# A change to a kernel

A Trainium2 kernel in raw Bass for eight cores. Each change is traced through the code before it is run; then its result is given, and at the end why.

## The inputs

From the reference program:

~~~python
kernel_name = 'mk_seq_preln_d1_jaxref_2048_332231'
def setup_inputs(seed: int = 0):
    np.random.seed(seed)
    _w = jnp.asarray
    def _L0_attn_setup():
        import jax, jax.numpy as jnp
        import numpy as np
        B, S, QD = (2, 4096, 2048)
        H, D = (32, 64)
        INNER = H * D
        key = jax.random.key(seed)
        ks = jax.random.split(key, 6)
        scale = 1.0 / np.sqrt(QD)
        return {'hidden_states': jax.random.normal(ks[0], (B, S, QD), dtype=jnp.float32), 'Wq': jax.random.normal(ks[1], (QD, INNER), dtype=jnp.float32) * scale, 'Wk': jax.random.normal(ks[2], (QD, INNER), dtype=jnp.float32) * scale, 'Wv': jax.random.normal(ks[3], (QD, INNER), dtype=jnp.float32) * scale, 'Wo': jax.random.normal(ks[4], (INNER, QD), dtype=jnp.float32) * (1.0 / np.sqrt(INNER)), 'bo': jax.random.normal(ks[5], (QD,), dtype=jnp.float32) * 0.01}
    _L0_attn_in = _L0_attn_setup()
    def _L0_ffn_setup():
        import jax, jax.numpy as jnp
        import numpy as np
        E, TOP_K, D, H = (8, 2, 2048, 1408)
        B, S = (2, 2048)
        key = jax.random.key(seed)
        ks = jax.random.split(key, 8)
        x = jax.random.normal(ks[0], (B, S, D), dtype=jnp.float32)
        gate_w = jax.random.normal(ks[1], (E, D), dtype=jnp.float32) * (1.0 / np.sqrt(D))
        gate_b = jax.random.normal(ks[2], (E,), dtype=jnp.float32) * 0.01
        bias = jnp.zeros((E,), dtype=jnp.float32)
        w1 = jax.random.normal(ks[3], (E, H, D), dtype=jnp.float32) * (1.0 / np.sqrt(D))
        b1 = jax.random.normal(ks[4], (E, H), dtype=jnp.float32) * 0.01
        w2 = jax.random.normal(ks[5], (E, D, H), dtype=jnp.float32) * (1.0 / np.sqrt(H))
        b2 = jax.random.normal(ks[6], (E, D), dtype=jnp.float32) * 0.01
        return {'x': x, 'gate_w': gate_w, 'gate_b': gate_b, 'bias': bias, 'w1': w1, 'b1': b1, 'w2': w2, 'b2': b2}
    _L0_ffn_in = _L0_ffn_setup()
    _d = {
        "L0_attn_hidden_states": _L0_attn_in["hidden_states"],
        "L0_attn_Wq": _L0_attn_in["Wq"],
        "L0_attn_Wk": _L0_attn_in["Wk"],
        "L0_attn_Wv": _L0_attn_in["Wv"],
        "L0_attn_Wo": _L0_attn_in["Wo"],
        "L0_attn_bo": _L0_attn_in["bo"],
        "L0_ffn_gate_w": _L0_ffn_in["gate_w"],
        "L0_ffn_gate_b": _L0_ffn_in["gate_b"],
        "L0_ffn_bias": _L0_ffn_in["bias"],
        "L0_ffn_w1": _L0_ffn_in["w1"],
        "L0_ffn_b1": _L0_ffn_in["b1"],
        "L0_ffn_w2": _L0_ffn_in["w2"],
        "L0_ffn_b2": _L0_ffn_in["b2"],
    }
    _x0 = _d["L0_attn_hidden_states"]
    _d["L0_attn_hidden_states"] = jax.random.normal(jax.random.fold_in(jax.random.key(seed), 1), (1, 8192, 2048), dtype=_x0.dtype)
    del _x0
    return _d
~~~

## The kernel

This version passes the check below. Parts that the changes do not touch are left out, as marked.

~~~python
import contextlib
import numpy as np
import ml_dtypes
import concourse.bass as bass
import concourse.mybir as mybir
from concourse.bass_utils import run_bass_kernel_spmd
F32 = mybir.dt.float32
BF16 = mybir.dt.bfloat16
I32 = mybir.dt.int32
U32 = mybir.dt.uint32
AF = mybir.ActivationFunctionType
ALU = mybir.AluOpType
AX = mybir.AxisListType
NCORES = 8
TOK = 1024
NTT = TOK // 128
D = 2048
NDT = D // 128
NPAIR = 16
FF = 1408
NHT = 11
NE = 8
KV_TOK = 8192
NKT = KV_TOK // 128
NG = NKT // 4
NB = 2 * NTT + NE - 1
EPS = 1e-5
FC = [(0, 512), (512, 1024), (1024, 1408)]
HG = [(0, 4), (4, 8), (8, 11)]
FAR = 1000000.0
def build_nc():
    nc = bass.Bass("TRN2", target_bir_lowering=False,
                   dynamic_dma_scratch_size=16384)
    def din(name, shape, dt=F32):
        return nc.dram_tensor(name, shape, dt, kind="ExternalInput").ap()
    def dtmp(name, shape, dt=BF16):
        return nc.dram_tensor(name, shape, dt, kind="Internal").ap()
    xr = din("xr", [KV_TOK, D])
    xt = din("xt", [NKT, 128, D])
# ... lines 40 to 52 left out
    cf32 = din("cf32", [128, 162])
    out = nc.dram_tensor("out", [TOK, D], F32, kind="ExternalOutput").ap()
# ... lines 55 to 60 left out
    xnt = dtmp("xnt", [128, NDT, TOK])
    xn2 = dtmp("xn2", [TOK, D])
    meand = dtmp("meand", [NG, 512], F32)
    rstdd = dtmp("rstdd", [2, 512], F32)
    RW = nc.alloc_sbuf_tensor("RW", [128, 65536], BF16)
    RX = nc.alloc_sbuf_tensor("RX", [128, 16384], BF16)
    RM = nc.alloc_sbuf_tensor("RM", [128, 10272], F32)
    RB = nc.alloc_sbuf_tensor("RB", [128, 1024], F32)
    cb = nc.alloc_sbuf_tensor("cb", [128, 512], BF16)
    cf = nc.alloc_sbuf_tensor("cf", [128, 162], F32)
    gw = nc.alloc_sbuf_tensor("gw", [128, NDT * NE], BF16)
    mv = nc.alloc_sbuf_tensor("mv", [128, 2 * NKT], F32)
    rstd = nc.alloc_sbuf_tensor("rstd", [128, NKT], F32)
    st = nc.alloc_sbuf_tensor("st", [128, 24], F32)
    ve = nc.alloc_sbuf_tensor("ve", [128, 8], F32)
    sd = nc.alloc_sbuf_tensor("sd", [128, 8], F32)
    gbb = nc.alloc_sbuf_tensor("gbb", [128, 16], F32)
    PS = nc.alloc_psum_tensor("PS", [128, 4096], F32)
    def bank(b, n=512):
        return PS[:, 512 * b:512 * b + n]
    def bank16(b):
        return PS[:].bitcast(BF16)[:, 1024 * b:1024 * b + 1024]
# ... lines 83 to 85 left out
    ones = cb[:, 384:512]
# ... lines 87 to 90 left out
    rm16 = RM[:].bitcast(BF16)
    def wspace(s, n=8192):
        return RW[:, 8192 * s:8192 * s + n]
    def xc_slot(n):
        return RX[:, 2048 * (n % 8):2048 * (n % 8) + 2048]
    def row_slot(r):
        return RM[:, 1024 * (r % 3):1024 * (r % 3) + 1024]
    def xt_slot(r):
        return RM[:, 3072 + 1024 * (r % 3):3072 + 1024 * (r % 3) + 1024]
    def k_slot(q, t):
        o = 12288 + 512 * (4 * (q % 2) + t)
        return rm16[:, o:o + 512]
    def v_slot(q, t):
        o = 12288 + 4096 + 520 * (4 * (q % 2) + t)
        return rm16[:, o:o + 520]
    v_all = rm16[:, 16384:16384 + 4160]
    def bc(i):
        return RB[:, 512 * i:512 * i + 512]
    def xnT(dt):
        return RW[:, 1024 * dt:1024 * dt + 1024]
    def wq_pair(p):
        return RW[:, 16384 + 2048 * p:16384 + 2048 * p + 2048]
    def wo_pair(p):
        o = 49152 + 2048 * p if p < 8 else 16384 + 2048 * (p - 8)
        return RW[:, o:o + 2048]
    def attnT(p):
        return RX[:, 1024 * p:1024 * p + 1024]
    def x1_tile(t):
        if t < 2:
            return RM[:, 2048 * t:2048 * t + 2048]
        rwf = RW[:].bitcast(F32)
        if t < 6:
            return rwf[:, 2048 * (t - 2):2048 * (t - 2) + 2048]
        return rwf[:, 16384 + 2048 * (t - 6):16384 + 2048 * (t - 6) + 2048]
# ... lines 125 to 127 left out
    def qT(p):
        return rm16[:, 16384 + 1024 * (p % 2):16384 + 1024 * (p % 2) + 1024]
    dn = RM[:, 9216:10240]
    def xn2_t(t):
        return rm16[:, 12288 + 2048 * (t % 2):12288 + 2048 * (t % 2) + 2048]
    def xn2T_t(t):
        return rm16[:, 16384 + 2048 * (t % 2):16384 + 2048 * (t % 2) + 2048]
# ... lines 135 to 171 left out
    def xg(b):
        return RX[:, 6144 + 2048 * (b % 2):6144 + 2048 * (b % 2) + 2048]
    def xTb(b):
        return RX[:, 10240 + 2048 * (b % 2):10240 + 2048 * (b % 2) + 2048]
    def ybuf(b):
        return RM[:, 2048 * (b % 2):2048 * (b % 2) + 2048]
# ... lines 178 to 183 left out
    def sem(name):
        return ctx.enter_context(nc.semaphore(name))
    const_in = sem("const_in")
# ... lines 187 to 192 left out
    row_in = [sem("row_in%d" % i) for i in range(3)]
    xt_in = [sem("xt_in%d" % i) for i in range(3)]
    mean_out = sem("mean_out")
    bc_in = [sem("bc_in%d" % i) for i in range(2)]
    xnt_out = sem("xnt_out")
    xnt_in = sem("xnt_in")
# ... lines 199 to 215 left out
    stats_done = sem("stats_done")
    ve_rdy = sem("ve_rdy")
    sd_rdy = sem("sd_rdy")
    rstd_rdy = sem("rstd_rdy")
    sub_done = sem("sub_done")
    proj_mm = sem("proj_mm")
    proj_evac = sem("proj_evac")
# ... lines 223 to 227 left out
    den_rdy = sem("den_rdy")
# ... lines 229 to 262 left out
    NI = NG * 32
    def bc_count(g, i):
        if g < 2:
            return g + 1
        return 2 + (g - i) // 2
    def sync_program(E):
        E.dma_start(out=cb[:], in_=cbf).then_inc(const_in, 16)
        E.dma_start(out=cf[:], in_=cf32).then_inc(const_in, 16)
        E.dma_start(out=gbb[:, 0:NE], in_=gate_b.to_broadcast([128, NE])).then_inc(const_in, 16)
        E.dma_start(out=gbb[:, NE:2 * NE], in_=bias_e.to_broadcast([128, NE])).then_inc(const_in, 16)
        for g in range(NG):
            def xt_piece(r):
                if r >= 3:
                    E.wait_ge(sub_done, r - 2)
                E.dma_start(out=xt_slot(r), in_=xt[r // 2, :, 1024 * (r % 2):1024 * (r % 2) + 1024]
                            ).then_inc(xt_in[r % 3], 16)
            for r in range(8 * g, 8 * g + 8):
                if r >= 3:
                    E.wait_ge(stats_done, r - 2)
                n = r // 2
                E.dma_start(out=row_slot(r), in_=xr[128 * n:128 * n + 128,
                                                    1024 * (r % 2):1024 * (r % 2) + 1024]
                            ).then_inc(row_in[r % 3], 16)
            for r in range(8 * g, 8 * g + 3):
                xt_piece(r)
            E.wait_ge(rstd_rdy, g + 1)
            mcol = mv[:].rearrange("p (n two) -> p n two", two=2)[:, 4 * g:4 * g + 4, 0]
            with nc.allow_non_contiguous_dma(reason="512 means"):
                E.dma_start(out=meand[g].rearrange("(t p) -> p t", p=128),
                            in_=mcol).then_inc(mean_out, 16)
                if g < 2:
                    E.dma_start(out=rstdd[g].rearrange("(t p) -> p t", p=128),
                                in_=rstd[:, 4 * g:4 * g + 4]).then_inc(mean_out, 16)
            E.wait_ge(mean_out, 16 * (2 * (g + 1) if g < 2 else g + 3))
            if 1 <= g < 4:
                E.wait_ge(sub_done, 8 if g == 1 else 16)
            elif g >= 4:
                E.wait_ge(sub_done, 8 * (g - 1))
            i = 0 if g < 2 else g % 2
            E.dma_start(out=bc(i), in_=meand[g:g + 1, :].to_broadcast([128, 512])
                        ).then_inc(bc_in[i], 16)
            if g < 2:
                E.dma_start(out=bc(1), in_=rstdd[g:g + 1, :].to_broadcast([128, 512])
                            ).then_inc(bc_in[1], 16)
            for r in range(8 * g + 3, 8 * g + 8):
                xt_piece(r)
            if g < 2:
                for n in range(4 * g, 4 * g + 4):
                    E.wait_ge(sub_done, 2 * n + 2)
                    E.dma_start(out=xnt[:, :, 128 * n:128 * n + 128],
                                in_=xc_slot(n).rearrange("p (dt k) -> p dt k", dt=NDT)
                                ).then_inc(xnt_out, 16)
        last = 32 * (NG - 1)
        E.wait_ge(xnt_out, 16 * NTT)
        E.wait_ge(proj_mm, last + 8)
        E.dma_start(out=RW[:, 0:16384].rearrange("p (dt k) -> p dt k", dt=NDT),
                    in_=xnt).then_inc(xnt_in, 16)
        E.wait_ge(wq_cast, 16 * 4)
        for s in range(4):
            E.wait_ge(proj_mm, last + 4 * (s + 3))
            E.dma_start(out=wspace(2 + s).rearrange("p (a k) -> p a k", a=4),
                        in_=wqb[4 * s:4 * s + 4].rearrange("a p k -> p a k")
                        ).then_inc(wq_in[s], 16)
        E.wait_ge(wo_cast, 16 * 4)
        E.wait_ge(proj_mm, NI)
        for s in range(2):
            E.dma_start(out=wspace(6 + s).rearrange("p (a k) -> p a k", a=4),
                        in_=wob[512 * s:512 * s + 512, :].rearrange("(a p) k -> p a k", p=128)
                        ).then_inc(wo_in[s], 16)
        E.wait_ge(sub_done, 2 * NKT)
        E.dma_start(out=bo_bc, in_=bo.to_broadcast([128, D])).then_inc(bo_in, 16)
        for t in range(2):
            E.dma_start(out=x1_tile(t), in_=xr[128 * t:128 * t + 128, :]).then_inc(x1_in[t], 16)
        E.wait_ge(q_mm, 8)
        for s in range(2):
# ... lines 338 to 341 left out
        for t in range(2, NTT):
            E.dma_start(out=x1_tile(t), in_=xr[128 * t:128 * t + 128, :]).then_inc(x1_in[t], 16)
        E.wait_ge(we_cast, 16 * 48)
        E.dma_start(out=w1p[2], in_=w1b[2][0:128, :]).then_inc(we_first[2], 16)
        for t in range(NTT - 1):
            E.wait_ge(ln2_nat, t + 1)
            E.dma_start(out=xn2[128 * t:128 * t + 128, :], in_=xn2_t(t)).then_inc(xn2_out[t % 2], 16)
            E.dma_start(out=out[128 * t:128 * t + 128, :], in_=x1_tile(t)).then_inc(out_head if t < 2 else out_init, 16)
        E.wait_ge(wo_mm, 4 * NTT)
        E.dma_start(out=w1p[0], in_=w1b[0][0:128, :]).then_inc(we_first[0], 16)
        t = NTT - 1
        E.wait_ge(ln2_nat, t + 1)
        E.dma_start(out=xn2[128 * t:128 * t + 128, :], in_=xn2_t(t)).then_inc(xn2_out[t % 2], 16)
        E.dma_start(out=w1p[1], in_=w1b[1][0:128, :]).then_inc(we_first[1], 16)
        E.wait_ge(bb_cast, 32)
        E.wait_ge(xb_rdy, NTT)
        E.dma_start(out=b1_bc, in_=b1b[0:1, :].to_broadcast([128, FF])).then_inc(b_first, 16)
        E.dma_start(out=b2_bc, in_=b2b[0:1, :].to_broadcast([128, D])).then_inc(b_first, 16)
        for i in range(3):
            E.dma_start(out=w2p[i], in_=w2b[i][0:128, :]).then_inc(we_first[3 + i], 16)
        E.dma_start(out=out[128 * t:128 * t + 128, :], in_=x1_tile(t)).then_inc(out_init, 16)
# ... lines 363 to 365 left out
    def gpsimd_program(E):
# ... lines 367 to 373 left out
        E.dma_start(out=gw[:], in_=gwt).then_inc(gw_in, 16)
        E.dma_start(out=b1b, in_=b1).then_inc(bb_cast, 16)
        E.dma_start(out=b2b, in_=b2).then_inc(bb_cast, 16)
        m = 0
        def pace():
            E.wait_ge(proj_mm, 32 + (15 * m) // 2)
# ... lines 380 to 408 left out
        def gather(b):
            E.indirect_dma_start(
                out=xg(b), out_offset=None, in_=xn2,
                in_offset=bass.IndirectOffsetOnAxis(ap=idx[:, b:b + 1], axis=0),
                bounds_check=last_tok, oob_is_err=False).then_inc(xg_in[b % 2], 16)
        def load(dst, table, ix, b, bound, s):
            E.indirect_dma_start(
                out=dst, out_offset=None, in_=table,
                in_offset=bass.IndirectOffsetOnAxis(ap=ix[:, b:b + 1], axis=0),
                bounds_check=bound, oob_is_err=False).then_inc(s, 16)
# ... lines 419 to 421 left out
        for b in range(NB):
# ... lines 423 to 431 left out
            if b + 2 < NB:
                E.wait_ge(xT_mm, 2 * b + 4 if b + 1 < NB else 0)
                gather(b + 2)
            E.wait_ge(yt_done, 4 * b + 4)
            if b + 1 < NB:
                load(b2_bc, b2b, bidx, b + 1, last_exp, b2_in)
            if b == 0:
                E.wait_ge(out_head, 16 * 2)
                E.wait_ge(out_init, 16 * (NTT - 2))
            else:
                E.wait_ge(y_out, 16 * b)
# ... lines 443 to 447 left out
    def vector_program(E):
        done = [0]
        def step(ins):
            ins.then_inc(dve_self, 1)
            done[0] += 1
            E.wait_ge(dve_self, done[0])
        def stats_group(g):
            for t in range(4):
                n = 4 * g + t
                for h in range(2):
                    r = 2 * n + h
                    E.wait_ge(row_in[r % 3], 16 * (r // 3 + 1))
                    E.bn_stats(st[:, 12 * h:12 * h + 6], row_slot(r)[:, 0:512])
                    E.bn_stats(st[:, 12 * h + 6:12 * h + 12],
                               row_slot(r)[:, 512:1024]).then_inc(stats_done, 1)
                E.wait_ge(stats_done, 2 * n + 2)
                step(E.bn_aggr(mv[:, 2 * n:2 * n + 2], st[:, 0:24]))
            var = mv[:].rearrange("p (n two) -> p n two", two=2)[:, 4 * g:4 * g + 4, 1]
            E.tensor_scalar_add(ve[:, 0:4], var, EPS).then_inc(ve_rdy, 1)
            E.wait_ge(sd_rdy, g + 1)
            E.reciprocal(rstd[:, 4 * g:4 * g + 4], sd[:, 0:4]).then_inc(rstd_rdy, 1)
        def sub_group(g):
            if g >= 2:
                E.wait_ge(proj_mm, 32 * (g - 1))
            i = 0 if g < 2 else g % 2
            E.wait_ge(bc_in[i], 16 * bc_count(g, i))
            if g < 2:
                E.wait_ge(bc_in[1], 16 * bc_count(g, 1))
            for t in range(4):
                n = 4 * g + t
                mean = bc(i)[:, 128 * t:128 * t + 128].unsqueeze(1).to_broadcast([128, 8, 128])
                for h in range(2):
                    r = 2 * n + h
                    E.wait_ge(xt_in[r % 3], 16 * (r // 3 + 1))
                    src = xt_slot(r).rearrange("p (dt k) -> p dt k", dt=8)
                    dst = xc_slot(n)[:, 1024 * h:1024 * h + 1024].rearrange(
                        "p (dt k) -> p dt k", dt=8)
                    if g < 2:
                        rs = bc(1)[:, 128 * t:128 * t + 128].unsqueeze(1).to_broadcast(
                            [128, 8, 128])
                        step(E.tensor_tensor(src, src, mean, ALU.subtract))
                        E.tensor_tensor(dst, src, rs, ALU.mult).then_inc(sub_done, 1)
                    else:
                        E.tensor_tensor(dst, src, mean, ALU.subtract).then_inc(sub_done, 1)
        E.wait_ge(const_in, 16 * 4)
        step(E.tensor_add(gbb[:, 0:NE], gbb[:, 0:NE], gbb[:, NE:2 * NE]))
        for g in range(NG):
            stats_group(g)
            sub_group(g)
        E.wait_ge(kv_mm, 4 * NG)
        for bk in range(6):
            np_ = 3 if bk < 5 else 1
# ... lines 500 to 504 left out
            E.tensor_tensor(
                ksr[:, 384 * bk:384 * bk + 128 * np_].rearrange("p (a k) -> p a k", k=128),
                mb, acc[:, :, 128:129].to_broadcast([128, np_, 128]),
                ALU.mult).then_inc(kvl_rdy, 1)
        for p in range(NPAIR):
            E.wait_ge(att_mm, p + 1)
            E.tensor_scalar_max(dn, PS[:, 2048:3072], 1e-6).then_inc(den_rdy, 1)
            E.wait_ge(den_inv, p + 1)
            E.tensor_mul(attnT(p), PS[:, 1024:2048], dn).then_inc(att_mul, 1)
        def res_chunk(t, c):
            bk = ((6, 7, 0, 1) if t % 2 == 0 else (2, 3, 4, 5))[c]
            xs = x1_tile(t)[:, 512 * c:512 * c + 512]
            if c == 0:
                E.wait_ge(xb_rdy, t + 1)
            E.wait_ge(wo_mm, 4 * t + c + 1)
            E.tensor_tensor(xs, bank(bk), xs, ALU.add).then_inc(res_add, 1)
            E.wait_ge(res_add, 4 * t + c + 1)
            ins = E.bn_stats(st[:, 6 * c:6 * c + 6], xs)
            if c == 3:
                step(ins)
        def ln2(t):
            step(E.bn_aggr(mv[:, 0:2], st[:, 0:24]))
            E.tensor_scalar_add(ve[:, 4:5], mv[:, 1:2], EPS).then_inc(ln2_ve, 1)
            E.wait_ge(ln2_sd, t + 1)
            if t >= 1:
                E.wait_ge(ln2_nat, t)
            step(E.reciprocal(ve[:, 6:7], sd[:, 4:5]))
            E.scalar_tensor_tensor(ve[:, 7:8], mv[:, 0:1], -1.0, ve[:, 6:7],
                                   ALU.mult, ALU.mult).then_inc(ln2_ab, 1)
        def t2_evac(t):
            a0 = 6 if t % 2 == 0 else 2
            E.wait_ge(t2_mm, 2 * t + 1)
            if t >= 2:
                E.wait_ge(gate_mm, t - 1)
            E.tensor_copy(xn2T_t(t)[:, 0:1024], bank16(a0)).then_inc(t2_dve, 1)
# ... lines 540 to 625 left out
        def xT_out(b):
            for h in range(2):
                E.wait_ge(xT_mm, 2 * b + h + 1)
                if b >= 2:
                    E.wait_ge(w1_mm, 3 * (b - 1))
                E.tensor_copy(xTb(b)[:, 1024 * h:1024 * h + 1024], bank16(h)).then_inc(xT_evac, 1)
        xT_out(0)
        for b in range(NB):
            def bias(c):
                a, z = FC[c]
                if c == 0 and b == 0:
                    E.wait_ge(b_first, 32)
                elif c == 0:
                    E.wait_ge(b1_in, 16 * b)
                E.wait_ge(w1_mm, 3 * b + c + 1)
                if b >= 1:
                    E.wait_ge(silu_done, 3 * (b - 1) + c + 1)
                E.tensor_tensor(zb[:, a:z], bank(c, z - a), b1_bc[:, a:z],
                                ALU.add).then_inc(zb_done, 1)
            def hT_out(c):
                a, z = FC[c]
                E.wait_ge(hT_mm, 3 * b + c + 1)
                if b >= 1 and c == 0:
                    E.wait_ge(w2_mm, 3 * b)
                o = 512 * (c % 2)
                E.tensor_copy(hT[:, a:z], bank16(3)[:, o:o + z - a]).then_inc(hT_evac, 1)
# ... lines 652 to 669 left out
    def scalar_program(E):
        done = [0]
        def step(ins):
            ins.then_inc(act_self, 1)
            done[0] += 1
            E.wait_ge(act_self, done[0])
        def root(g):
            E.wait_ge(ve_rdy, g + 1)
            if g >= 1:
                E.wait_ge(rstd_rdy, g)
            E.activation(sd[:, 0:4], ve[:, 0:4], AF.Sqrt).then_inc(sd_rdy, 1)
        E.wait_ge(vones, 1)
        root(0)
        for i in range(NI):
# ... lines 684 to 686 left out
            if i % 32 == 0:
                E.wait_ge(rstd_rdy, g + 1)
            E.wait_ge(proj_mm, i + 1)
            if q >= 2:
                E.wait_ge(kv_mm, q - 1)
            scale = 1.0 if g < 2 else rstd[:, n:n + 1]
            if c % 2 == 0:
                E.activation(k_slot(q, t), bank(6 + i % 2), AF.Relu,
                             scale=scale).then_inc(proj_evac, 1)
            else:
                E.activation(v_slot(q, t).rearrange("p (a k) -> p a k", k=130)[:, :, 0:128],
                             bank(6 + i % 2).rearrange("p (a k) -> p a k", k=128), AF.Identity,
                             scale=scale).then_inc(proj_evac, 1)
            if i % 32 == 11 and g + 1 < NG:
                root(g + 1)
        def q_out(p):
            o = 3072 if p % 2 == 0 else 0
            E.wait_ge(q_mm, p + 1)
            if p >= 2:
                E.wait_ge(att_mm, p - 1)
            E.activation(qT(p), PS[:, o:o + 1024], AF.Relu).then_inc(q_evac, 1)
        def invert(p):
            E.wait_ge(den_rdy, p + 1)
            step(E.activation(dn, dn, AF.Ln))
            E.activation(dn, dn, AF.Exp, scale=-1.0).then_inc(den_inv, 1)
        E.wait_ge(kv_mm, 4 * NG)
        q_out(0)
        for p in range(1, NPAIR):
# ... lines 715 to 717 left out
        def ln2(t):
            E.wait_ge(ln2_ve, t + 1)
            E.activation(sd[:, 4:5], ve[:, 4:5], AF.Sqrt).then_inc(ln2_sd, 1)
            E.wait_ge(ln2_ab, t + 1)
            if t >= 2:
                E.wait_ge(xn2_out[t % 2], 16 * (t // 2))
                E.wait_ge(t2_mm, 2 * (t - 1))
            E.activation(xn2_t(t), x1_tile(t), AF.Identity, bias=ve[:, 7:8],
                         scale=ve[:, 6:7]).then_inc(ln2_nat, 1)
        def t2_evac(t):
            a1 = 7 if t % 2 == 0 else 3
            E.wait_ge(t2_mm, 2 * t + 2)
            if t >= 2:
                E.wait_ge(gate_mm, t - 1)
            E.copy(xn2T_t(t)[:, 1024:2048], bank16(a1)).then_inc(t2_act, 1)
# ... lines 733 to 739 left out
        for b in range(NB):
# ... lines 741 to 745 left out
            E.wait_ge(yt_done, 4 * b + 4)
            E.activation(ybuf(b), ybuf(b), AF.Copy, scale=gslot[:, b:b + 1]).then_inc(y_rdy, 1)
    def tensor_program(E):
        E.wait_ge(const_in, 16 * 4)
        pend = [None]
        def kv_products(q):
            j = q % 4
            E.wait_ge(proj_evac, 4 * (2 * q + 2))
            for t in range(4):
                for a in range(4):
                    p = 4 * j + a
                    o = 512 * (p // 3) + 129 * (p % 3)
                    ins = E.matmul(PS[:, o:o + 129], k_slot(q, t)[:, 128 * a:128 * a + 128],
                                   v_slot(q, t)[:, 130 * a:130 * a + 129],
                                   start=(q < 4 and t == 0 and p % 3 == 0),
                                   stop=(q >= 4 * NG - 4 and t == 3), skip_group_check=True)
            ins.then_inc(kv_mm, 1)
        for i in range(NI):
            g, c, t = i // 32, (i // 4) % 8, i % 4
            n = 4 * g + t
            if c == 0:
                E.wait_ge(sub_done, 2 * n + 2)
            if g == 0 and t == 0:
                E.wait_ge(w_in[c], 16)
            if i >= 2:
                E.wait_ge(proj_evac, i - 1)
            for dt in range(NDT):
                ins = E.matmul(bank(6 + i % 2), xc_slot(n)[:, 128 * dt:128 * dt + 128],
                               wspace(c)[:, 512 * dt:512 * dt + 512],
                               start=(dt == 0), stop=(dt == NDT - 1))
            ins.then_inc(proj_mm, 1)
            if c % 2 == 0 and t == 0 and i > 0:
                kv_products(i // 8 - 1)
        kv_products(4 * NG - 1)
        def q_proj(p):
            o = 6 if p % 2 == 0 else 0
            if p == 0:
                E.wait_ge(proj_evac, NI)
                E.wait_ge(xnt_in, 16)
            if p == 1:
                E.wait_ge(kvl_rdy, 2)
            if p % 4 == 0:
                E.wait_ge(wq_in[p // 4], 16)
            if p >= 2:
                E.wait_ge(q_evac, p - 1)
            for dt in range(NDT):
                for c in range(2):
                    ins = E.matmul(bank(o + c), wq_pair(p)[:, 128 * dt:128 * dt + 128],
                                   xnT(dt)[:, 512 * c:512 * c + 512],
                                   start=(dt == 0), stop=(dt == NDT - 1))
            ins.then_inc(q_mm, 1)
        def attend(p):
            E.wait_ge(q_evac, p + 1)
            if p == 0:
                E.wait_ge(kvl_rdy, 6)
            else:
                E.wait_ge(att_mul, p)
            for c in range(2):
                E.matmul(bank(4 + c), ksr[:, 128 * p:128 * p + 128],
                         qT(p)[:, 512 * c:512 * c + 512], start=True, stop=True)
            for c in range(2):
                ins = E.matmul(bank(2 + c), kvl[:, 128 * p:128 * p + 128],
                               qT(p)[:, 512 * c:512 * c + 512], start=True, stop=True)
            ins.then_inc(att_mm, 1)
# ... lines 810 to 814 left out
        def out_proj(t, c):
# ... lines 816 to 818 left out
            if t >= 2:
                E.wait_ge(res_add, 4 * (t - 2) + c + 1)
                if c < 2:
                    E.wait_ge(t2_dve if c == 0 else t2_act, t - 1)
                if c == 2:
                    E.wait_ge(gate_rd, t - 1)
# ... lines 825 to 833 left out
        def transpose2(t):
            a0 = 6 if t % 2 == 0 else 2
            E.wait_ge(ln2_nat, t + 1)
            E.wait_ge(res_add, 4 * t + 2)
            for h in range(2):
                for u in range(8):
                    d0 = 1024 * h + 128 * u
                    ins = E.transpose(bank16(a0 + h)[:, 128 * u:128 * u + 128],
                                      xn2_t(t)[:, d0:d0 + 128], ident)
                ins.then_inc(t2_mm, 1)
        def gate(t):
            a2 = 0 if t % 2 == 0 else 4
            E.wait_ge(t2_dve, t + 1)
            E.wait_ge(t2_act, t + 1)
            E.wait_ge(res_add, 4 * t + 3)
            if t == 0:
                E.wait_ge(gw_in, 16)
            for dt in range(NDT):
                ins = E.matmul(bank(a2, NE), xn2T_t(t)[:, 128 * dt:128 * dt + 128],
                               gw[:, 8 * dt:8 * dt + 8], start=(dt == 0), stop=(dt == NDT - 1))
            ins.then_inc(gate_mm, 1)
# ... lines 855 to 865 left out
        E.matmul(bank(0, 64), ltri, mk, start=True, stop=False, skip_group_check=True)
# ... lines 867 to 878 left out
        def xT(b):
            E.wait_ge(xg_in[b % 2], 16 * (b // 2 + 1))
            if b == 0:
                E.wait_ge(rank_rd, 1)
            else:
                E.wait_ge(zb_done, 3 * (b - 1) + 2)
            for h in range(2):
                for u in range(8):
                    d0 = 1024 * h + 128 * u
                    ins = E.transpose(bank16(h)[:, 128 * u:128 * u + 128],
                                      xg(b)[:, d0:d0 + 128], ident)
                ins.then_inc(xT_mm, 1)
# ... lines 891 to 907 left out
            def h_turn(c):
                a, z = FC[c]
                E.wait_ge(silu_done, 3 * b + c + 1)
                if b >= 1 or c >= 1:
                    E.wait_ge(hT_evac, 3 * b + c)
                o = 512 * (c % 2)
                for u in range((z - a) // 128):
                    ins = E.transpose(bank16(3)[:, o + 128 * u:o + 128 * u + 128],
                                      hrow[:, a + 128 * u:a + 128 * u + 128], ident)
                ins.then_inc(hT_mm, 1)
# ... lines 918 to 946 left out
        def _(E):
            sync_program(E)
        @block.gpsimd
        def _(E):
            gpsimd_program(E)
        @block.vector
        def _(E):
            vector_program(E)
        @block.scalar
        def _(E):
            scalar_program(E)
        @block.tensor
        def _(E):
            tensor_program(E)
    return nc
_NC_CACHE = []
def kernel(L0_attn_hidden_states, L0_attn_Wq, L0_attn_Wk, L0_attn_Wv,
           L0_attn_Wo, L0_attn_bo, L0_ffn_gate_w, L0_ffn_gate_b, L0_ffn_bias,
           L0_ffn_w1, L0_ffn_b1, L0_ffn_w2, L0_ffn_b2):
    def f32(a):
        return np.asarray(a, dtype=np.float32)
    def flat(a):
        return np.ascontiguousarray(a)
    x = f32(L0_attn_hidden_states).reshape(KV_TOK, D)
    def by_chunk(w):
        return flat(w.reshape(NDT, 128, 4, 512).transpose(2, 1, 0, 3).reshape(4, 128, NDT * 512))
# ... lines 973 to 984 left out
    cf32 = np.zeros((128, 162), dtype=np.float32)
# ... lines 986 to 989 left out
    if not _NC_CACHE:
# ... lines 991 to 1005 left out
    for c in range(NCORES):
        own = np.concatenate([x[TOK * c:TOK * c + TOK], x[:TOK * c], x[TOK * c + TOK:]], axis=0)
        m = dict(common)
        m["xr"] = own
# ... lines 1010 to 1016 left out
~~~

## The check

Each version is built for the chip and then run in the instruction-level simulator with its race detector on. The run must end, and the outputs must be finite and agree with the reference within bounds. A version can fail by a data race, a semaphore race, a deadlock, NaN or inf, wrong values, a read of memory that it has not written, or a refusal by the build. The simulator fills memory that was never written with NaN and refuses most reads of bytes that still belong to an earlier tile.

## Change 1, to the kernel above

~~~diff
--- before.py
+++ after.py
@@ -35,7 +35,7 @@
         return nc.dram_tensor(name, shape, dt, kind="ExternalInput").ap()
     def dtmp(name, shape, dt=BF16):
         return nc.dram_tensor(name, shape, dt, kind="Internal").ap()
-    xr = din("xr", [KV_TOK, D])
+    xr = din("xr", [TOK, D])
     xt = din("xt", [NKT, 128, D])
     wk = din("wk", [4, 128, NDT * 512])
     wv = din("wv", [4, 128, NDT * 512])
@@ -58,10 +58,8 @@
     w2b = [dtmp("w2b_%d" % g, [NE * 128, (b - a) * D]) for g, (a, b) in enumerate(HG)]
     b1b = dtmp("b1b", [NE, FF])
     b2b = dtmp("b2b", [NE, D])
-    xnt = dtmp("xnt", [128, NDT, TOK])
+    xct = dtmp("xct", [NTT, 128, D])
     xn2 = dtmp("xn2", [TOK, D])
-    meand = dtmp("meand", [NG, 512], F32)
-    rstdd = dtmp("rstdd", [2, 512], F32)
     RW = nc.alloc_sbuf_tensor("RW", [128, 65536], BF16)
     RX = nc.alloc_sbuf_tensor("RX", [128, 16384], BF16)
     RM = nc.alloc_sbuf_tensor("RM", [128, 10272], F32)
@@ -69,7 +67,8 @@
     cb = nc.alloc_sbuf_tensor("cb", [128, 512], BF16)
     cf = nc.alloc_sbuf_tensor("cf", [128, 162], F32)
     gw = nc.alloc_sbuf_tensor("gw", [128, NDT * NE], BF16)
-    mv = nc.alloc_sbuf_tensor("mv", [128, 2 * NKT], F32)
+    std = nc.alloc_sbuf_tensor("std", [128, NKT], F32)
+    mv = nc.alloc_sbuf_tensor("mv", [128, 2], F32)
     rstd = nc.alloc_sbuf_tensor("rstd", [128, NKT], F32)
     st = nc.alloc_sbuf_tensor("st", [128, 24], F32)
     ve = nc.alloc_sbuf_tensor("ve", [128, 8], F32)
@@ -88,15 +87,23 @@
     pcol = cf[:, 128:129]
     pcol1 = cf[:, 129:130]
     ttrow = cf[:, 130:146]
+    eps_c = cf[:, 146:147]
+    teps_c = cf[:, 147:148]
     rm16 = RM[:].bitcast(BF16)
     def wspace(s, n=8192):
         return RW[:, 8192 * s:8192 * s + n]
     def xc_slot(n):
         return RX[:, 2048 * (n % 8):2048 * (n % 8) + 2048]
-    def row_slot(r):
-        return RM[:, 1024 * (r % 3):1024 * (r % 3) + 1024]
-    def xt_slot(r):
-        return RM[:, 3072 + 1024 * (r % 3):3072 + 1024 * (r % 3) + 1024]
+    def xt_slot(n):
+        return RM[:, 2048 * (n % 2):2048 * (n % 2) + 2048]
+    def mean_bc(n):
+        return RM[:, 4096 + 128 * (n % 2):4096 + 128 * (n % 2) + 128]
+    xsum = RM[:, 4352:4480]
+    qsum = RM[:, 4480:4608]
+    def xpart(k):
+        return rm16[:, 9216 + 128 * k:9216 + 128 * k + 128]
+    def qpart(k):
+        return rm16[:, 9600 + 128 * k:9600 + 128 * k + 128]
     def k_slot(q, t):
         o = 12288 + 512 * (4 * (q % 2) + t)
         return rm16[:, o:o + 512]
@@ -104,10 +111,10 @@
         o = 12288 + 4096 + 520 * (4 * (q % 2) + t)
         return rm16[:, o:o + 520]
     v_all = rm16[:, 16384:16384 + 4160]
-    def bc(i):
-        return RB[:, 512 * i:512 * i + 512]
-    def xnT(dt):
-        return RW[:, 1024 * dt:1024 * dt + 1024]
+    thr = RB[:, 0:1024]
+    def xcT(dt, c):
+        return RW[:, 0:16384].rearrange("p (t k) -> p t k", t=NTT)[
+            :, 4 * c:4 * c + 4, 128 * dt:128 * dt + 128]
     def wq_pair(p):
         return RW[:, 16384 + 2048 * p:16384 + 2048 * p + 2048]
     def wo_pair(p):
@@ -190,12 +197,9 @@
     wq_cast = sem("wq_cast")
     wo_cast = sem("wo_cast")
     we_cast = sem("we_cast")
-    row_in = [sem("row_in%d" % i) for i in range(3)]
-    xt_in = [sem("xt_in%d" % i) for i in range(3)]
-    mean_out = sem("mean_out")
-    bc_in = [sem("bc_in%d" % i) for i in range(2)]
-    xnt_out = sem("xnt_out")
-    xnt_in = sem("xnt_in")
+    xt_in = [sem("xt_in%d" % i) for i in range(2)]
+    xct_out = sem("xct_out")
+    xct_in = sem("xct_in")
     wq_in = [sem("wq_in%d" % i) for i in range(4)]
     wo_in = [sem("wo_in%d" % i) for i in range(4)]
     bo_in = sem("bo_in")
@@ -213,13 +217,16 @@
     dve_self = sem("dve_self")
     act_self = sem("act_self")
     vones = sem("vones")
-    stats_done = sem("stats_done")
-    ve_rdy = sem("ve_rdy")
-    sd_rdy = sem("sd_rdy")
+    xpart_rdy = sem("xpart_rdy")
+    qpart_rdy = sem("qpart_rdy")
+    sum_mm = sem("sum_mm")
+    sub_done = sem("sub_done")
+    xc_rdy = sem("xc_rdy")
+    sq_done = sem("sq_done")
+    sq_red = sem("sq_red")
     rstd_rdy = sem("rstd_rdy")
-    sub_done = sem("sub_done")
     proj_mm = sem("proj_mm")
-    proj_evac = sem("proj_evac")
+    bank_evac = sem("bank_evac")
     kv_mm = sem("kv_mm")
     kvl_rdy = sem("kvl_rdy")
     q_mm = sem("q_mm")
@@ -261,62 +268,40 @@
     yt_done = sem("yt_done")
     y_rdy = sem("y_rdy")
     NI = NG * 32
-    def bc_count(g, i):
-        if g < 2:
-            return g + 1
-        return 2 + (g - i) // 2
+    sums_before = [(0, None), (1, 0)]
+    sums_after = {0: (2, 1), 1: (3, 2), 2: (None, 3),
+                  5: (4, None), 11: (5, 4), 18: (6, 5), 24: (7, 6)}
+    for g in range(1, NG):
+        for j in range(4):
+            n = 4 * (g + 1) + j
+            if n <= NKT:
+                sums_after[32 * g + 8 * j] = (n if n < NKT else None, n - 1)
+    sums_at = sorted(sums_after)
+    def turn(i):
+        return i + len(sums_before) + sum(1 for k in sums_at if k < i)
+    mean_use, std_use = {}, {}
+    for k, (m, v) in enumerate(sums_before):
+        mean_use[m], std_use[v] = k + 1, k + 1
+    for i in sums_at:
+        m, v = sums_after[i]
+        mean_use[m], std_use[v] = turn(i) + 2, turn(i) + 2
     def sync_program(E):
         E.dma_start(out=cb[:], in_=cbf).then_inc(const_in, 16)
         E.dma_start(out=cf[:], in_=cf32).then_inc(const_in, 16)
         E.dma_start(out=gbb[:, 0:NE], in_=gate_b.to_broadcast([128, NE])).then_inc(const_in, 16)
         E.dma_start(out=gbb[:, NE:2 * NE], in_=bias_e.to_broadcast([128, NE])).then_inc(const_in, 16)
-        for g in range(NG):
-            def xt_piece(r):
-                if r >= 3:
-                    E.wait_ge(sub_done, r - 2)
-                E.dma_start(out=xt_slot(r), in_=xt[r // 2, :, 1024 * (r % 2):1024 * (r % 2) + 1024]
-                            ).then_inc(xt_in[r % 3], 16)
-            for r in range(8 * g, 8 * g + 8):
-                if r >= 3:
-                    E.wait_ge(stats_done, r - 2)
-                n = r // 2
-                E.dma_start(out=row_slot(r), in_=xr[128 * n:128 * n + 128,
-                                                    1024 * (r % 2):1024 * (r % 2) + 1024]
-                            ).then_inc(row_in[r % 3], 16)
-            for r in range(8 * g, 8 * g + 3):
-                xt_piece(r)
-            E.wait_ge(rstd_rdy, g + 1)
-            mcol = mv[:].rearrange("p (n two) -> p n two", two=2)[:, 4 * g:4 * g + 4, 0]
-            with nc.allow_non_contiguous_dma(reason="512 means"):
-                E.dma_start(out=meand[g].rearrange("(t p) -> p t", p=128),
-                            in_=mcol).then_inc(mean_out, 16)
-                if g < 2:
-                    E.dma_start(out=rstdd[g].rearrange("(t p) -> p t", p=128),
-                                in_=rstd[:, 4 * g:4 * g + 4]).then_inc(mean_out, 16)
-            E.wait_ge(mean_out, 16 * (2 * (g + 1) if g < 2 else g + 3))
-            if 1 <= g < 4:
-                E.wait_ge(sub_done, 8 if g == 1 else 16)
-            elif g >= 4:
-                E.wait_ge(sub_done, 8 * (g - 1))
-            i = 0 if g < 2 else g % 2
-            E.dma_start(out=bc(i), in_=meand[g:g + 1, :].to_broadcast([128, 512])
-                        ).then_inc(bc_in[i], 16)
-            if g < 2:
-                E.dma_start(out=bc(1), in_=rstdd[g:g + 1, :].to_broadcast([128, 512])
-                            ).then_inc(bc_in[1], 16)
-            for r in range(8 * g + 3, 8 * g + 8):
-                xt_piece(r)
-            if g < 2:
-                for n in range(4 * g, 4 * g + 4):
-                    E.wait_ge(sub_done, 2 * n + 2)
-                    E.dma_start(out=xnt[:, :, 128 * n:128 * n + 128],
-                                in_=xc_slot(n).rearrange("p (dt k) -> p dt k", dt=NDT)
-                                ).then_inc(xnt_out, 16)
+        for n in range(NKT):
+            if n >= 2:
+                if n - 2 < NTT:
+                    E.wait_ge(xc_rdy, 2 * (n - 2) + 2)
+                    E.dma_start(out=xct[n - 2], in_=xc_slot(n - 2)).then_inc(xct_out, 16)
+                E.wait_ge(sq_red, n - 1)
+            E.dma_start(out=xt_slot(n), in_=xt[n]).then_inc(xt_in[n % 2], 16)
         last = 32 * (NG - 1)
-        E.wait_ge(xnt_out, 16 * NTT)
+        E.wait_ge(xct_out, 16 * NTT)
         E.wait_ge(proj_mm, last + 8)
-        E.dma_start(out=RW[:, 0:16384].rearrange("p (dt k) -> p dt k", dt=NDT),
-                    in_=xnt).then_inc(xnt_in, 16)
+        E.dma_start(out=RW[:, 0:16384].rearrange("p (t k) -> p t k", t=NTT),
+                    in_=xct.rearrange("t p k -> p t k")).then_inc(xct_in, 16)
         E.wait_ge(wq_cast, 16 * 4)
         for s in range(4):
             E.wait_ge(proj_mm, last + 4 * (s + 3))
@@ -329,7 +314,8 @@
             E.dma_start(out=wspace(6 + s).rearrange("p (a k) -> p a k", a=4),
                         in_=wob[512 * s:512 * s + 512, :].rearrange("(a p) k -> p a k", p=128)
                         ).then_inc(wo_in[s], 16)
-        E.wait_ge(sub_done, 2 * NKT)
+        E.wait_ge(sq_red, NKT)
+        E.wait_ge(rstd_rdy, NKT)
         E.dma_start(out=bo_bc, in_=bo.to_broadcast([128, D])).then_inc(bo_in, 16)
         for t in range(2):
             E.dma_start(out=x1_tile(t), in_=xr[128 * t:128 * t + 128, :]).then_inc(x1_in[t], 16)
@@ -451,49 +437,36 @@
             ins.then_inc(dve_self, 1)
             done[0] += 1
             E.wait_ge(dve_self, done[0])
-        def stats_group(g):
-            for t in range(4):
-                n = 4 * g + t
-                for h in range(2):
-                    r = 2 * n + h
-                    E.wait_ge(row_in[r % 3], 16 * (r // 3 + 1))
-                    E.bn_stats(st[:, 12 * h:12 * h + 6], row_slot(r)[:, 0:512])
-                    E.bn_stats(st[:, 12 * h + 6:12 * h + 12],
-                               row_slot(r)[:, 512:1024]).then_inc(stats_done, 1)
-                E.wait_ge(stats_done, 2 * n + 2)
-                step(E.bn_aggr(mv[:, 2 * n:2 * n + 2], st[:, 0:24]))
-            var = mv[:].rearrange("p (n two) -> p n two", two=2)[:, 4 * g:4 * g + 4, 1]
-            E.tensor_scalar_add(ve[:, 0:4], var, EPS).then_inc(ve_rdy, 1)
-            E.wait_ge(sd_rdy, g + 1)
-            E.reciprocal(rstd[:, 4 * g:4 * g + 4], sd[:, 0:4]).then_inc(rstd_rdy, 1)
-        def sub_group(g):
-            if g >= 2:
-                E.wait_ge(proj_mm, 32 * (g - 1))
-            i = 0 if g < 2 else g % 2
-            E.wait_ge(bc_in[i], 16 * bc_count(g, i))
-            if g < 2:
-                E.wait_ge(bc_in[1], 16 * bc_count(g, 1))
-            for t in range(4):
-                n = 4 * g + t
-                mean = bc(i)[:, 128 * t:128 * t + 128].unsqueeze(1).to_broadcast([128, 8, 128])
-                for h in range(2):
-                    r = 2 * n + h
-                    E.wait_ge(xt_in[r % 3], 16 * (r // 3 + 1))
-                    src = xt_slot(r).rearrange("p (dt k) -> p dt k", dt=8)
-                    dst = xc_slot(n)[:, 1024 * h:1024 * h + 1024].rearrange(
-                        "p (dt k) -> p dt k", dt=8)
-                    if g < 2:
-                        rs = bc(1)[:, 128 * t:128 * t + 128].unsqueeze(1).to_broadcast(
-                            [128, 8, 128])
-                        step(E.tensor_tensor(src, src, mean, ALU.subtract))
-                        E.tensor_tensor(dst, src, rs, ALU.mult).then_inc(sub_done, 1)
-                    else:
-                        E.tensor_tensor(dst, src, mean, ALU.subtract).then_inc(sub_done, 1)
+        def in_parts(total, part, rdy):
+            step(E.tensor_copy(part(0), total))
+            step(E.tensor_sub(total, total, part(0)))
+            step(E.tensor_copy(part(1), total))
+            step(E.tensor_sub(total, total, part(1)))
+            E.tensor_copy(part(2), total).then_inc(rdy, 1)
+        def sum_x(n):
+            E.wait_ge(xt_in[n % 2], 16 * (n // 2 + 1))
+            step(E.reduce_sum(xsum, xt_slot(n).rearrange("p (dt k) -> p k dt", dt=NDT), axis=AX.X))
+            in_parts(xsum, xpart, xpart_rdy)
         E.wait_ge(const_in, 16 * 4)
         step(E.tensor_add(gbb[:, 0:NE], gbb[:, 0:NE], gbb[:, NE:2 * NE]))
-        for g in range(NG):
-            stats_group(g)
-            sub_group(g)
+        sum_x(0)
+        for n in range(NKT):
+            if n >= 1:
+                E.wait_ge(bank_evac, std_use[n - 1])
+                E.reciprocal(rstd[:, n - 1:n], std[:, n - 1:n]).then_inc(rstd_rdy, 1)
+            E.wait_ge(bank_evac, mean_use[n])
+            xv = xt_slot(n).rearrange("p (dt k) -> p dt k", dt=NDT)
+            E.tensor_tensor(xv, xv, mean_bc(n).unsqueeze(1).to_broadcast([128, NDT, 128]),
+                            ALU.subtract).then_inc(sub_done, 1)
+            if n + 1 < NKT:
+                sum_x(n + 1)
+            E.wait_ge(sq_done, 2 * n + 2)
+            ins = E.reduce_sum(qsum, xt_slot(n).rearrange("p (dt k) -> p k dt", dt=NDT), axis=AX.X)
+            ins.then_inc(sq_red, 1)
+            E.wait_ge(sq_red, n + 1)
+            in_parts(qsum, qpart, qpart_rdy)
+        E.wait_ge(bank_evac, std_use[NKT - 1])
+        E.reciprocal(rstd[:, NKT - 1:NKT], std[:, NKT - 1:NKT]).then_inc(rstd_rdy, 1)
         E.wait_ge(kv_mm, 4 * NG)
         for bk in range(6):
             np_ = 3 if bk < 5 else 1
@@ -508,7 +481,7 @@
                 ALU.mult).then_inc(kvl_rdy, 1)
         for p in range(NPAIR):
             E.wait_ge(att_mm, p + 1)
-            E.tensor_scalar_max(dn, PS[:, 2048:3072], 1e-6).then_inc(den_rdy, 1)
+            E.tensor_tensor(dn, PS[:, 2048:3072], thr, ALU.max).then_inc(den_rdy, 1)
             E.wait_ge(den_inv, p + 1)
             E.tensor_mul(attnT(p), PS[:, 1024:2048], dn).then_inc(att_mul, 1)
         def res_chunk(t, c):
@@ -673,32 +646,71 @@
             ins.then_inc(act_self, 1)
             done[0] += 1
             E.wait_ge(act_self, done[0])
-        def root(g):
-            E.wait_ge(ve_rdy, g + 1)
-            if g >= 1:
-                E.wait_ge(rstd_rdy, g)
-            E.activation(sd[:, 0:4], ve[:, 0:4], AF.Sqrt).then_inc(sd_rdy, 1)
+        uses = [0]
+        def sums_out(m, v):
+            bk = 6 + uses[0] % 2
+            uses[0] += 1
+            E.wait_ge(sum_mm, sums[0] + 1)
+            sums[0] += 1
+            if m is not None:
+                ins = E.activation(mean_bc(m), bank(bk, 128), AF.Copy, scale=1.0 / D)
+            if v is not None:
+                ins = E.activation(std[:, v:v + 1], bank(bk)[:, 128:129], AF.Sqrt, bias=eps_c,
+                                   scale=1.0 / D)
+                if v < NTT:
+                    ins = E.activation(thr[:, 128 * v:128 * v + 128], bank(bk)[:, 256:384],
+                                       AF.Sqrt, bias=teps_c, scale=1e-12 / D)
+            ins.then_inc(bank_evac, 1)
+        def centred(n, h):
+            if h == 0:
+                E.wait_ge(sub_done, n + 1)
+                if n == NTT:
+                    E.wait_ge(xct_out, 16 * NTT)
+            E.copy(xc_slot(n)[:, 1024 * h:1024 * h + 1024],
+                   xt_slot(n)[:, 1024 * h:1024 * h + 1024]).then_inc(xc_rdy, 1)
+        def squared(n, h):
+            E.wait_ge(xc_rdy, 2 * n + 2)
+            sl = xt_slot(n)[:, 1024 * h:1024 * h + 1024]
+            E.activation(sl, sl, AF.Square).then_inc(sq_done, 1)
+        E.wait_ge(const_in, 16 * 4)
         E.wait_ge(vones, 1)
-        root(0)
+        sums = [0]
+        for m, v in sums_before:
+            sums_out(m, v)
+            for h in range(2):
+                centred(m, h)
+            for h in range(2):
+                squared(m, h)
         for i in range(NI):
             g, c, t = i // 32, (i // 4) % 8, i % 4
             n = 4 * g + t
             q = 4 * g + c // 2
-            if i % 32 == 0:
-                E.wait_ge(rstd_rdy, g + 1)
+            bk = 6 + uses[0] % 2
+            uses[0] += 1
+            if c == 0:
+                E.wait_ge(rstd_rdy, n + 1)
             E.wait_ge(proj_mm, i + 1)
             if q >= 2:
                 E.wait_ge(kv_mm, q - 1)
-            scale = 1.0 if g < 2 else rstd[:, n:n + 1]
             if c % 2 == 0:
-                E.activation(k_slot(q, t), bank(6 + i % 2), AF.Relu,
-                             scale=scale).then_inc(proj_evac, 1)
+                E.activation(k_slot(q, t), bank(bk), AF.Relu,
+                             scale=rstd[:, n:n + 1]).then_inc(bank_evac, 1)
             else:
                 E.activation(v_slot(q, t).rearrange("p (a k) -> p a k", k=130)[:, :, 0:128],
-                             bank(6 + i % 2).rearrange("p (a k) -> p a k", k=128), AF.Identity,
-                             scale=scale).then_inc(proj_evac, 1)
-            if i % 32 == 11 and g + 1 < NG:
-                root(g + 1)
+                             bank(bk).rearrange("p (a k) -> p a k", k=128), AF.Identity,
+                             scale=rstd[:, n:n + 1]).then_inc(bank_evac, 1)
+            if i in sums_after:
+                m, v = sums_after[i]
+                sums_out(m, v)
+                if m is not None and i < 4:
+                    for h in range(2):
+                        centred(m, h)
+                    for h in range(2):
+                        squared(m, h)
+            for d, part in ((2, centred), (3, centred), (4, squared), (5, squared)):
+                m = sums_after[i - d][0] if i - d >= 4 and i - d in sums_after else None
+                if m is not None:
+                    part(m, d % 2)
         def q_out(p):
             o = 3072 if p % 2 == 0 else 0
             E.wait_ge(q_mm, p + 1)
@@ -750,7 +762,7 @@
         pend = [None]
         def kv_products(q):
             j = q % 4
-            E.wait_ge(proj_evac, 4 * (2 * q + 2))
+            E.wait_ge(bank_evac, turn(8 * q + 7) + 1)
             for t in range(4):
                 for a in range(4):
                     p = 4 * j + a
@@ -760,28 +772,57 @@
                                    start=(q < 4 and t == 0 and p % 3 == 0),
                                    stop=(q >= 4 * NG - 4 and t == 3), skip_group_check=True)
             ins.then_inc(kv_mm, 1)
+        uses = [0]
+        def sums(m, v):
+            bk = 6 + uses[0] % 2
+            if uses[0] >= 2:
+                E.wait_ge(bank_evac, uses[0] - 1)
+            uses[0] += 1
+            if m is not None:
+                E.wait_ge(xpart_rdy, m + 1)
+                for k in range(3):
+                    ins = E.matmul(bank(bk, 128), ones, xpart(k), start=(k == 0), stop=(k == 2),
+                                   skip_group_check=True)
+            if v is not None:
+                E.wait_ge(qpart_rdy, v + 1)
+                for k in range(3):
+                    ins = E.matmul(bank(bk)[:, 128:129], qpart(k), ones[:, 0:1],
+                                   start=(m is None and k == 0), stop=(k == 2),
+                                   skip_group_check=True)
+                if v < NTT:
+                    for k in range(3):
+                        ins = E.matmul(bank(bk)[:, 256:384], ones, qpart(k), start=False,
+                                       stop=(k == 2), skip_group_check=True)
+            ins.then_inc(sum_mm, 1)
+        for m, v in sums_before:
+            sums(m, v)
         for i in range(NI):
             g, c, t = i // 32, (i // 4) % 8, i % 4
             n = 4 * g + t
             if c == 0:
-                E.wait_ge(sub_done, 2 * n + 2)
+                E.wait_ge(xc_rdy, 2 * n + 2)
             if g == 0 and t == 0:
                 E.wait_ge(w_in[c], 16)
-            if i >= 2:
-                E.wait_ge(proj_evac, i - 1)
+            bk = 6 + uses[0] % 2
+            if uses[0] >= 2:
+                E.wait_ge(bank_evac, uses[0] - 1)
+            uses[0] += 1
             for dt in range(NDT):
-                ins = E.matmul(bank(6 + i % 2), xc_slot(n)[:, 128 * dt:128 * dt + 128],
+                ins = E.matmul(bank(bk), xc_slot(n)[:, 128 * dt:128 * dt + 128],
                                wspace(c)[:, 512 * dt:512 * dt + 512],
                                start=(dt == 0), stop=(dt == NDT - 1))
             ins.then_inc(proj_mm, 1)
             if c % 2 == 0 and t == 0 and i > 0:
                 kv_products(i // 8 - 1)
+            if i in sums_after:
+                m, v = sums_after[i]
+                sums(m, v)
         kv_products(4 * NG - 1)
         def q_proj(p):
             o = 6 if p % 2 == 0 else 0
             if p == 0:
-                E.wait_ge(proj_evac, NI)
-                E.wait_ge(xnt_in, 16)
+                E.wait_ge(bank_evac, turn(NI))
+                E.wait_ge(xct_in, 16)
             if p == 1:
                 E.wait_ge(kvl_rdy, 2)
             if p % 4 == 0:
@@ -791,7 +832,7 @@
             for dt in range(NDT):
                 for c in range(2):
                     ins = E.matmul(bank(o + c), wq_pair(p)[:, 128 * dt:128 * dt + 128],
-                                   xnT(dt)[:, 512 * c:512 * c + 512],
+                                   xcT(dt, c),
                                    start=(dt == 0), stop=(dt == NDT - 1))
             ins.then_inc(q_mm, 1)
         def attend(p):
@@ -987,6 +1028,8 @@
     cf32[:, 128] = np.arange(128)
     cf32[:, 129] = np.arange(128) + 1
     cf32[:, 130:146] = np.arange(16) % 8
+    cf32[:, 146] = EPS
+    cf32[:, 147] = 1e-12 * EPS
     if not _NC_CACHE:
         _NC_CACHE.append(build_nc())
     nc = _NC_CACHE[0]
@@ -1006,7 +1049,7 @@
     for c in range(NCORES):
         own = np.concatenate([x[TOK * c:TOK * c + TOK], x[:TOK * c], x[TOK * c + TOK:]], axis=0)
         m = dict(common)
-        m["xr"] = own
+        m["xr"] = flat(own[:TOK])
         m["xt"] = flat(own.reshape(NKT, 128, NDT, 128).transpose(0, 3, 2, 1)
                        .reshape(NKT, 128, D))
         in_maps.append(m)
~~~

### Trace

1. The diff, hunk by hunk.
- `xr` shrinks to `[TOK, D]`. `xnt`, `meand`, `rstdd` leave and `xct` `[8,128,2048]` arrives. `std` is new and `mv` becomes `[128,2]`.
- `cf` columns 146 and 147 become `eps_c` and `teps_c`. RM gets two 2048-wide `xt_slot`s, `mean_bc`, `xsum`, `qsum`, `xpart`, `qpart`. RB becomes `thr`, and `xcT` replaces `xnT`.
- Semaphores are renamed; `bank_evac` counts every use of banks 6 and 7. `sums_before`, `sums_after`, `turn`, `mean_use`, `std_use` are new.
- Sync: one load per tile, and stores to `xct`. Vector: sums, subtract, three-part splits, reciprocals, `thr` in the maximum. Scalar: `sums_out`, `centred`, `squared`. Tensor: `sums`. Host: two constants and a sliced `xr`.

2. RM layout in fp32 columns: `xt_slot` 0..4096, `mean_bc` 4096..4352, `xsum` 4352..4480, `qsum` 4480..4608. `xpart` starts at bf16 9216 (fp32 4608) and ends at 4800; `qpart` ends at 4992. `k_slot` starts at bf16 12288 (6144). Nothing overlaps. SBUF falls: `std` adds 256 bytes, `mv` loses 504.

3. Do the counts match? `turn(i) = i + 2 + #(keys < i)`. `turn(0)=2`, after two early sums. Its following sums have index 3, and `mean_use[2] = turn(0)+2 = 4` is the count after that evacuation. `turn(1)=1+2+1=4`. Tensor and Scalar both take `6 + uses[0] % 2` in the order proj i, sums i, so banks match. Each use gives one `bank_evac`: `ins.then_inc` stands once in `sums_out` and once per projection branch. Tensor's `bank_evac >= uses-1` frees the use two back. `turn(NI)` is the total, as `q_proj` needs.

4. Does the schedule cover every tile? Keys 0,1,2,5,11,18,24 give means 2..7 and deviations 1..6. Then `32*g+8*j` with n=4(g+1)+j gives (8,7) at 32, (9,8) at 40, and so on to (63,62) at 472 and (None,63) at 480. Every m and v from 0 to 63 appears once, in increasing order.

5. First trips, for deadlock. Vector sums tile 0; Tensor `sums(0,None)`; Scalar raises `bank_evac` to 1. Vector subtracts tile 0 and sums tile 1, then waits `sq_done >= 2`; Scalar's `centred(0)` and `squared(0)` give it. Vector makes `qpart` 1, so `sums(1,0)` runs and `bank_evac` is 2. Vector n=1 takes rstd 0, subtracts, and `sum_x(2)` needs xt[2], after `sq_red >= 1`, already met. Scalar squares tile 1 before its loop, giving `qpart_rdy` 2 for `sums(2,1)` at i=0.
 At i=1 Scalar wants `rstd_rdy >= 2`: deviation 1 was evacuated at i=0. At i=2 it wants 3, evacuated at i=1; at i=3 it wants 4, evacuated by (None,3) at i=2, whose `qpart_rdy >= 4` follows `squared(3)` inside i=1. No cycle.

6. Middle trip. i=24: Tensor does proj 24, `kv_products(2)` (evacuations through i=23), `sums(7,6)`. Scalar centres tile 7 at 26, 27 and squares at 28, 29, so qpart 8 exists for (8,7) at 32. Scalar at 35 wants `rstd_rdy >= 8`; deviation 7 came at 32. At i=34 `centred(8)` waits `xct_out >= 128`: sync at n=9 needs `xc_rdy >= 16`, met at 27, before it waits on `sq_red`. This closes.

7. Last trip. (63,62) at 472; `centred(63)` at 474, 475; `squared` at 476, 477; (None,63) at 480. Tensor's i=483 wants `xc_rdy >= 128`, met; Scalar there wants `rstd_rdy >= 64`, and Vector's final reciprocal waits `std_use[63] = turn(480)+2`, evacuated at 480. It ends.

8. Can `xc_slot` be overwritten under a reader? `centred(8)` writes slot 0 at i=34 after `proj_mm >= 35`; tile 0's last matmul is i=28. The `xct` reads are closed by `xct_out`. Tile 12 writes slot 4 at i=66, after tile 4's last use at 60. Closed.

9. Are the xt slots and small buffers safe? xt[n] waits `sq_red >= n-1`, which is tile n-2's reduce, the last reader, after squares and copies. `xpart` is rewritten only after `mean_use[n]`, which follows `sum_mm`; `qpart` for n only after `std_use[n-1]` at the top of the trip. The un-stepped third copy of a split is covered by the same waits. `mean_bc(m)` is rewritten after Scalar has passed `sub_done >= m-1` in `centred(m-2)`.
 Within one `sums_out` only the last activation increments; the Trainium skill gives ScalarE a strict FIFO, and all of them precede that increment on one engine. The old statistics code leaned on the same pattern over two `bn_stats`, but the FIFO is the ground here.

10. PSUM flags in `sums`. With m present, the first matmul has `start`, which clears the bank's bits, so columns 128 and 256..384 overwrite on their first `start=False` matmul and add after. With m None, k=0 at column 128 starts. The skill's PSUM page states exactly this idiom for groups on disjoint columns. Tensor writes one of banks 6, 7 while Scalar reads the other; kv products end in bank 5.

11. Arithmetic. `ones.T @ xpart` broadcasts the column sum per token; three bf16 parts keep nearly fp32. `qpart.T @ ones[:,0:1]` puts variance sums on token partitions, so `std` and rstd fit the K and V scales. Q now lacks rstd, so numerator and denominator both grow by std; `thr = sqrt(1e-12*(var+EPS)) = 1e-6*std` scales the clamp equally. `thr` column 128v+k is token 128v+k, which is the order in `xcT(dt, c)` (tiles 4c..4c+3). Vector has waited `std_use[63]`, so `thr` is complete.

12. Operand legality. `xcT` is `[128,4,128]` against `bank(o+c)` of `[128,512]`: equal element counts, partition in dim 0, later steps inside the row. Whether the builder insists on equal ranks is not shown; this remains a small risk. `qpart` and `ones` are both bf16. Reduce outputs are fp32. Bias columns are fp32 `[128,1]`, and Scalar now waits `const_in`.

13. Later tenants. x1 tiles 0 and 1 land on the xt slots after `sq_red >= NKT`; `bo_bc` also waits `rstd_rdy >= NKT`, covering `qpart`'s last read. Its place is left out, as are any later RB users and any other user of `cf` 146 and up. `xr` is read in the printed code only for rows under 1024. The RW reload waits `proj_mm >= last+8`, as weights 0 and 1 require.

14. The riskiest new access is Scalar's overwrite of `xc_slot` at tile 8, closed by `E.wait_ge(xct_out, 16 * NTT)` and `proj_mm`. Counts, banks and numerics all agree; the residue is the rank of `xcT` and unseen users of RB. The forecast is a pass.

Verdict before the run: it passes the check (chance of passing: 86 in 100).

### Result

The version passed the check. It also gave the right result on a Trainium2 chip.

## Why change 1 passed

A near version deadlocked:

~~~text
DeadlockException: Deadlock detected!
simulate(): machine quiescent with 5 timeline(s) still parked — deadlock:
  Core 0: DVE waits for ACT, ACT waits for DVE.
  Core 0: DVE is stuck at I-1012 (EventSemaphore, just before kernel.py:456): bank_evac (Sem169) is 8 and must be >= 15. ACT I-3922 (Activation, kernel.py:696) would add 1, but comes 2 instructions after I-3920, where ACT is stuck; 569 more instructions would add to it.
  Core 0: ACT is stuck at I-3920 (EventSemaphore, just before kernel.py:696): rstd_rdy (Sem167) is 3 and must be >= 4. DVE I-1015 (Reciprocal, kernel.py:460) would add 1, but comes 3 instructions after I-1012, where DVE is stuck; 60 more instructions would add to it.
[cut]
~~~

From that version to this one:

~~~diff
--- before.py
+++ after.py
@@ -271,5 +271,5 @@
     sums_before = [(0, None), (1, 0)]
     sums_after = {0: (2, 1), 1: (3, 2), 2: (None, 3),
-                  8: (4, None), 12: (5, 4), 16: (6, 5), 24: (7, 6)}
+                  5: (4, None), 11: (5, 4), 18: (6, 5), 24: (7, 6)}
     for g in range(1, NG):
         for j in range(4):
@@ -452,11 +452,11 @@
         sum_x(0)
         for n in range(NKT):
+            if n >= 1:
+                E.wait_ge(bank_evac, std_use[n - 1])
+                E.reciprocal(rstd[:, n - 1:n], std[:, n - 1:n]).then_inc(rstd_rdy, 1)
             E.wait_ge(bank_evac, mean_use[n])
             xv = xt_slot(n).rearrange("p (dt k) -> p dt k", dt=NDT)
             E.tensor_tensor(xv, xv, mean_bc(n).unsqueeze(1).to_broadcast([128, NDT, 128]),
                             ALU.subtract).then_inc(sub_done, 1)
-            if n >= 1:
-                E.wait_ge(bank_evac, std_use[n - 1])
-                E.reciprocal(rstd[:, n - 1:n], std[:, n - 1:n]).then_inc(rstd_rdy, 1)
             if n + 1 < NKT:
                 sum_x(n + 1)
@@ -703,5 +703,5 @@
                 m, v = sums_after[i]
                 sums_out(m, v)
-                if m is not None and i < 8:
+                if m is not None and i < 4:
                     for h in range(2):
                         centred(m, h)
@@ -709,5 +709,5 @@
                         squared(m, h)
             for d, part in ((2, centred), (3, centred), (4, squared), (5, squared)):
-                m = sums_after[i - d][0] if i - d >= 8 and i - d in sums_after else None
+                m = sums_after[i - d][0] if i - d >= 4 and i - d in sums_after else None
                 if m is not None:
                     part(m, d % 2)
~~~

The tightest place is the first four projection trips. At i=3 Scalar waits `E.wait_ge(rstd_rdy, n + 1)`, that is 4. The fourth reciprocal is Vector's, at the head of trip n=4, after `E.wait_ge(bank_evac, std_use[3])`: turn(2)+2 = 6+2 = 8. Scalar reaches 8 with the sums of i=2, before that wait. Only afterwards does Vector wait for `mean_use[4]`, turn(5)+2 = 12, which needs the evacuations of i=3, 4 and 5.

The near version put `mean_use[n]` first and scheduled mean 4 after projection 8: 8+2+3+2 = 15. Its message shows exactly that: DVE has `bank_evac` 8 and needs 15, ACT has `rstd_rdy` 3 and needs 4, and the missing Reciprocal lies behind DVE's wait. Count 8 had already satisfied `std_use[3]`.

The hoisted reciprocal alone breaks this cycle. Moving the key from 8 to 5 would not, since 5 still lies behind i=3 (not run separately). The new keys are needed all the same. In the near version keys 8 and 12 are four trips apart. Scalar squares tile 4 at i=12 and 13, after its wait for the sums (5, 4) at i=12, and those sums need the `qpart` that follows these squares. By the code (not run) that is a second cycle. Keys 5, 11, 18 and 24 are at least six apart, so tile 4 is squared at i=9 and 10, before the sums at 11. The rule comes from the code and the message: an engine stops at its first unmet wait, so an increment behind it cannot come.

The trace in hindsight. The forecast was right. Step 5 decided it, with the right counts: deviation 3 is evacuated at i=2 and needed at i=3. It closes with "No cycle" without setting the reciprocal against the `mean_use[4]` wait in Vector's trip 4, the order that keeps the cycle out; step 14 names the `xc_slot` overwrite as riskiest instead. The build settles step 12's doubt over the rank of `xcT`. Step 13 rests partly on left-out lines, as it says. Step 9 takes ScalarE's FIFO as completion order for activations that carry no increment; the skill states FIFO queues, and the runs raised no complaint.

To carry over. When a change makes two engines feed each other by counts, compute each wait's value for the first trips and check that no engine, before issuing the increment its peer needs for the current item, waits for a later item that itself needs that increment.
